# A change to a kernel

A Trainium2 kernel in Tile. Each change is traced through the code before it is run; then its result is given, and at the end why.

## The inputs

The reference program's inputs, by name, type and shape:

~~~text
x: float32 [8, 100, 512]
ctx_2048: float32 [8, 361, 512]
itok_BxS_0_1023: int32 [8, 100]
mask_BxS2_ik0: int32 [8, 361]
mask_BxS2_ff1: float32 [8, 361]
L0_xattn_W_kvc: float32 [512, 128]
L0_xattn_W_dq: float32 [512, 192]
L0_xattn_W_uq: float32 [192, 2048]
L0_xattn_W_qr: float32 [192, 1024]
L0_xattn_W_uk: float32 [128, 2048]
L0_xattn_W_kr: float32 [128, 64]
L0_xattn_W_uv: float32 [128, 2048]
L0_xattn_W_o: float32 [2048, 512]
L0_ffn_router_w: float32 [512, 8]
L0_ffn_gate_up_w: float32 [8, 512, 512]
L0_ffn_down_w: float32 [8, 256, 512]
L0_ffn_shared_gate_w: float32 [512, 256]
L0_ffn_shared_up_w: float32 [512, 256]
L0_ffn_shared_down_w: float32 [256, 512]
L1_xattn_Wq: float32 [512, 512]
L1_xattn_bq: float32 [512]
L1_xattn_Wk: float32 [512, 512]
L1_xattn_bk: float32 [512]
L1_xattn_Wv: float32 [512, 512]
L1_xattn_bv: float32 [512]
L1_xattn_Wo: float32 [512, 512]
L1_xattn_bo: float32 [512]
L1_xattn_ln_gamma: float32 [512]
L1_xattn_ln_beta: float32 [512]
L1_xattn_residual_scale: float32 []
L1_ffn_w1: float32 [2048, 512]
L1_ffn_w2: float32 [512, 2048]
L2_xattn_Wq: float32 [512, 512]
L2_xattn_bq: float32 [512]
L2_xattn_Wk: float32 [512, 512]
L2_xattn_bk: float32 [512]
L2_xattn_Wv: float32 [512, 512]
L2_xattn_bv: float32 [512]
L2_xattn_Wo: float32 [512, 512]
L2_xattn_bo: float32 [512]
L2_ffn_w_gate_up: float32 [4096, 512]
L2_ffn_w_down: float32 [512, 2048]
L3_xattn_Wq: float32 [512, 512]
L3_xattn_bq: float32 [512]
L3_xattn_Wk: float32 [512, 512]
L3_xattn_bk: float32 [512]
L3_xattn_Wv: float32 [512, 512]
L3_xattn_bv: float32 [512]
L3_xattn_Wqf: float32 [64, 32]
L3_xattn_Wkf: float32 [64, 32]
L3_xattn_Wo: float32 [512, 512]
L3_xattn_bo: float32 [512]
L3_ffn_topk_idx: int32 [2, 256, 4]
L3_ffn_topk_weight: float32 [2, 256, 4]
L3_ffn_gate_weight: float32 [16, 352, 512]
L3_ffn_up_weight: float32 [16, 352, 512]
L3_ffn_down_weight: float32 [16, 512, 352]
~~~

## The kernel

This version passes the check below. Parts that the changes do not touch are left out, as marked.

~~~python
from contextlib import ExitStack, contextmanager
import concourse.bass as bass
import concourse.tile as tile
from concourse import mybir
from concourse.masks import make_identity
from concourse._compat import with_exitstack
F32 = mybir.dt.float32
BF16 = mybir.dt.bfloat16
I32 = mybir.dt.int32
AF = mybir.ActivationFunctionType
ALU = mybir.AluOpType
AX = mybir.AxisListType
NB, LQ, D, LK = 8, 100, 512, 361
T = NB * LQ
# ... lines 15 to 17 left out
KD = D // 128
NH = 16
KCH = [(0, 128), (128, 128), (256, 105)]
HD = 32
# ... lines 22 to 34 left out
GQ, GW = 25, 128
NG = LQ // GQ
# ... lines 37 to 40 left out
def decoder_kernel(ctx: ExitStack, tc: tile.TileContext, a: dict, out: bass.AP):
# ... lines 42 to 45 left out
    small = ctx.enter_context(tc.tile_pool(name="small", bufs=4))
    dram = ctx.enter_context(tc.tile_pool(name="dram", bufs=1, space=bass.MemoryType.DRAM))
    psum = ctx.enter_context(tc.tile_pool(name="psum", bufs=4, space=bass.MemoryType.PSUM))
# ... lines 49 to 51 left out
        return psum.tile([128, 2, 512], F32, tag="ps2", name="ps2", bufs=2)
    turn = [0]
    def evac(dst, src):
        turn[0] += 1
        if turn[0] % 2:
            nc.vector.tensor_copy(dst, src)
        else:
            nc.scalar.copy(dst, src)
# ... lines 60 to 68 left out
    def matmul(dst, **args):
        ins = nc.tensor.matmul(dst, **args)
        if pinned[0]:
            tc.keep_in_program_order(ins)
    def transpose(dst, src, unit):
        ins = nc.tensor.transpose(dst, src, unit)
        if pinned[0]:
            tc.keep_in_program_order(ins)
    @contextmanager
    def in_order():
        pinned[0] = True
        yield
        pinned[0] = False
    def mm(dst, pairs):
        for i, (lhsT, rhs) in enumerate(pairs):
            matmul(dst, lhsT=lhsT, rhs=rhs, start=(i == 0), stop=(i == len(pairs) - 1))
    def skewed(items, first, second):
        behind = None
        for item in items:
            got = first(item)
            if behind is not None:
                second(*behind)
            behind = (item, got)
        second(*behind)
# ... lines 93 to 131 left out
    def norm_stats(src, nt, rows=128):
# ... lines 133 to 140 left out
        nc.vector.reciprocal(rstd, rstd)
        return mv, rstd
    def normed(dst, src, stats, t):
        mv, rstd = stats
        nc.vector.tensor_scalar(dst, src[:, t, :], mv[:, t, 0:1], rstd[:, t : t + 1], ALU.subtract, ALU.mult)
    def tile_stats(mv, rstd, src, held=False):
# ... lines 147 to 149 left out
        ins = nc.scalar.activation(rstd, mv[:, 1:2], AF.Sqrt, bias=eps[: src.shape[0]])
        if held:
            tc.keep_in_program_order(ins)
        nc.vector.reciprocal(rstd, rstd)
    def transposed(dst, src, rows):
# ... lines 155 to 159 left out
        evac(dst, p[:, : KD * rows].rearrange("p (k q) -> p k q", k=KD))
    def layer_norm_T(pool, yT, nt=NTT, stats=None, held=False):
# ... lines 162 to 165 left out
        for t, rows in TILES[:nt]:
            tile_stats(mv[:, t, :], rstd[:, t : t + 1], x[:, t, :], held and t == 0)
# ... lines 168 to 174 left out
    def out_to_x(oT, pieces, tiles=TILES):
# ... lines 176 to 184 left out
    def compressed_rows(kcT, cx, w):
# ... lines 186 to 188 left out
        nc.scalar.copy(kcT, p[:, :LK])
# ... lines 190 to 197 left out
    def window_attention():
        NWIN = NB * NG
        HQ = 4
        with ExitStack() as st:
            res = st.enter_context(tc.tile_pool(name="l0", bufs=1))
            wk = res.tile([128, NWIN, 2, GW], F32, name="wk")
# ... lines 204 to 217 left out
            with tc.tile_pool(name="l0s", bufs=1) as sp, tc.tile_pool(name="l0c", bufs=2) as cp, in_order():
# ... lines 219 to 230 left out
                def load_cx(b):
                    cxs[b] = cp.tile([128, KD, LK], F32, name="cx", bufs=3)
                    nc.sync.dma_start(out=cxs[b], in_=a["ctxT"][b])
# ... lines 234 to 239 left out
                def compress(b):
                    compressed_rows(both[:, b, 0, :], cxs.pop(b), w)
# ... lines 242 to 323 left out
                def norm_batches(b0):
                    for b in range(b0, b0 + 4):
                        st6 = small.tile([LQ, 6], F32, name="st")
                        tc.keep_in_program_order(nc.vector.bn_stats(st6, xb[:, b, :]))
                        nc.vector.bn_aggr(mvb[:, b, :], st6)
                    four = slice(b0, b0 + 4)
                    nc.scalar.activation(rstdb[:, four], mvb[:, four, 1], AF.Sqrt, bias=eps[:LQ])
                    nc.vector.reciprocal(rstdb[:, four], rstdb[:, four])
# ... lines 332 to 383 left out
                def hidden(b):
# ... lines 385 to 392 left out
                    tc.keep_in_program_order(
# ... lines 394 to 403 left out
                def windows(b):
                    for g in range(NG):
# ... lines 406 to 413 left out
                        tc.keep_in_program_order(
                            nc.sync.dma_start(out=wk[:, i, :, :], in_=both[:, b, :, bass.ds(v, GW)])
# ... lines 416 to 446 left out
                for b in range(NB):
                    p = ps1()
                    for g in range(NG):
                        transpose(p[:, g * KVC : (g + 1) * KVC], wk[:, b * NG + g, 0, :], ident)
# ... lines 451 to 476 left out
            def project(Q, n):
# ... lines 478 to 483 left out
                def part(h):
                    p = ps2()
                    begun.append((h, p))
                    for i, w in enumerate((w_qa, w_qr)):
                        matmul(p[:, i, :HT], lhsT=w[:, 0, h, :], rhs=qcT[:, 0, toks], start=True, stop=False)
                    if h % 2 == 0:
                        return
                    for h, p in begun:
                        for i, w in enumerate((w_qa, w_qr)):
                            rows = slice(i * R, (i + 1) * R)
                            matmul(p[:, i, :HT], lhsT=w[rows, 1, h, :], rhs=qcT[rows, 1, toks], start=False, stop=True)
                    for h, p in begun:
                        by_g = p[:, :, :HT].rearrange("p i (w q) -> p i w q", q=GQ)
                        nc.scalar.copy(qa[:, :, h, :], by_g[:, 0])
                        nc.vector.tensor_tensor(
                            qr[:, :, h, :], by_g[:, 1], ropeq[:, toks].rearrange("p (w q) -> p w q", q=GQ), ALU.mult
                        )
                    begun.clear()
                return qa, qr, [lambda h=h: part(h) for h in range(HQ)]
            def weigh(b, qa, qr):
                s = ps1()
                for g in range(NG):
                    i, j = b * NG + g, b % 4 * NG + g
                    mm(
                        s[:LQ, g * GW : (g + 1) * GW],
                        [(q[:, j, :, :].rearrange("p h q -> p (h q)"), wk[:, i, m, :]) for m, q in enumerate((qa, qr))],
                    )
                sc = hp.tile([LQ, NG, GW], F32, name="sc")
                nc.vector.scalar_tensor_tensor(
                    sc,
                    hide[:, b * NG : (b + 1) * NG, :],
                    NEG,
                    s[:LQ, :].rearrange("p (g k) -> p g k", g=NG),
                    ALU.mult,
                    ALU.add,
                )
                nmx = small.tile([LQ, NG], F32, name="nmx")
                nc.vector.tensor_reduce(nmx, sc, AX.X, ALU.max, negate=True)
                l = small.tile([LQ, NG], F32, name="l")
                for g in range(NG):
                    nc.scalar.activation(
                        sc[:, g, :], sc[:, g, :], AF.Exp, bias=nmx[:, g : g + 1], accum_out=l[:, g : g + 1]
                    )
                nc.vector.reciprocal(l, l)
                nc.vector.tensor_tensor(sc, sc, l.unsqueeze(2).to_broadcast([LQ, NG, GW]), ALU.mult)
                return sc
            def gather(b, sc):
                pt = ps1()
                for g in range(NG):
                    transpose(pt[:, g * LQ : (g + 1) * LQ], sc[:, g, :], ident[:LQ, :LQ])
                pT = hp.tile([GW, NG, LQ], F32, name="pT")
                evac(pT, pt[:, : NG * LQ].rearrange("p (g q) -> p g q", g=NG))
                p = ps1()
                for g in range(NG):
                    mm(p[:, g * LQ : (g + 1) * LQ], [(kcw[:, b * NG + g, :], pT[:, g, :])])
                evac(
                    oc[:, :, b * LQ : (b + 1) * LQ].rearrange("p h (g q) -> p g h q", g=NG),
                    p[:, : NG * LQ].rearrange("p (g h q) -> p g h q", g=NG, h=HQ),
                )
# ... lines 543 to 571 left out
            for part in coming[2]:
                part()
            late = []
            behind = []
            def settle():
                b, sc = behind.pop()
                while late and late[0][1] * 128 < (b + 1) * LQ:
                    outward(*late.pop(0))
                gather(b, sc)
            for u, (Q, n) in enumerate(units):
                qa, qr, _ = coming
                parts = []
                if u + 1 < len(units):
# ... lines 585 to 587 left out
                    parts = coming[2]
                for j in range(4):
                    b = n * 4 + j
                    sc = weigh(b, qa, qr)
                    if parts:
                        parts[j]()
# ... lines 594 to 607 left out
    def latent_attention():
        scale = scale0
        with ExitStack() as st:
# ... lines 611 to 621 left out
            nc.vector.tensor_scalar(qrope, rope[:, :, :LQ], scale, None, ALU.mult)
            qcT = res.tile([96, 2, T], F32, name="qcT")
            with tc.tile_pool(name="l0y", bufs=1) as yp:
# ... lines 625 to 646 left out
            for b in range(NB):
                cx = hp.tile([128, KD, LK], F32, name="cx", bufs=1)
                nc.sync.dma_start(out=cx, in_=a["ctxT"][b])
# ... lines 650 to 664 left out
                nc.scalar.activation(wbias[:, b, :], kid, AF.Abs, bias=seg[:, b : b + 1])
# ... lines 666 to 669 left out
            for g in range(NH // HG):
# ... lines 671 to 677 left out
                for i in range(HG):
                    cols = slice(i * 128, (i + 1) * 128)
                    qn = hp.tile([128, T], F32, name="qn", bufs=1)
                    for n in range(2):
# ... lines 682 to 687 left out
                        nc.scalar.mul(out=qabs[:, i, toks], in_=p[:, :HT], mul=scale)
                qr = qrz[g % 2]
                for n in range(2):
# ... lines 691 to 697 left out
                    for dst, src, j in ((t1, px, 0), (t2, pr, 1)):
                        nc.vector.tensor_tensor(
                            dst.rearrange("p (b q) -> p b q", q=LQ),
# ... lines 701 to 708 left out
                def weigh(b):
                    toks = slice(b * LQ, (b + 1) * LQ)
                    s = ps2()
                    for i in range(HG):
                        mm(
                            s[:LQ, i, :LK],
                            [(qabs[:, i, toks], kcT[:, b, :]), (qr[:, i, toks], krT[:, b, :])],
                        )
                    sc = hp.tile([LQ, HG, LK], F32, name="sc", bufs=1)
                    nc.vector.tensor_tensor(
                        sc, s[:LQ, :, :LK], wbias[:, b : b + 1, :].to_broadcast([LQ, HG, LK]), ALU.add
                    )
                    nmx = small.tile([LQ, HG], F32, name="nmx")
                    nc.vector.tensor_reduce(nmx, sc, AX.X, ALU.max, negate=True)
                    l = small.tile([LQ, HG], F32, name="l")
                    for i in range(HG):
                        nc.scalar.activation(
                            sc[:, i, :], sc[:, i, :], AF.Exp, bias=nmx[:, i : i + 1], accum_out=l[:, i : i + 1]
                        )
                    nc.vector.reciprocal(l, l)
                    for i in range(HG):
                        nc.vector.tensor_scalar(sc[:, i, :], sc[:, i, :], l[:, i : i + 1], None, ALU.mult)
                    return sc
                def gather(b, sc):
                    toks = slice(b * LQ, (b + 1) * LQ)
                    pT = probs_T(hp, sc)
                    p = ps1()
                    mm(
                        p[:, : HG * LQ],
                        [
                            (kc[:kn, b, c, :], pT[:kn, c, :, :].rearrange("p i q -> p (i q)"))
                            for c, (_, kn) in enumerate(KCH)
                        ],
                    )
                    evac(oc[:, :, toks], p[:, : HG * LQ].rearrange("p (i q) -> p i q", i=HG))
                skewed(range(NB), weigh, gather)
# ... lines 745 to 755 left out
    def probs_T(pool, sc):
# ... lines 757 to 760 left out
        pT = pool.tile([128, 3, 2, LQ], F32, name="pT")
        evac(
            pT[:, 0:2, :, :].rearrange("p c i q -> p i c q"),
            p[:, :, : 2 * LQ].rearrange("p i (c q) -> p i c q", c=2),
        )
        kn = KCH[2][1]
        evac(pT[:kn, 2, :, :], p[:kn, :, 2 * LQ : 3 * LQ])
        return pT
    def gated(pool, dst, rows, gate, up, n):
# ... lines 770 to 778 left out
        nc.vector.tensor_tensor(dst, sg[:rows, :n], pu[:rows, :n], ALU.mult)
    def top2_experts(far_rows, aside, follow):
        NP = NSB // 2
        with ExitStack() as st, in_order():
# ... lines 783 to 788 left out
            def norm():
                with tc.tile_pool(name="f0n", bufs=2) as hp:
# ... lines 791 to 849 left out
            before = res.tile([128, E0, E0], F32, name="before")
# ... lines 851 to 895 left out
            slot = res.tile(shape, F32, name="slot")
# ... lines 897 to 904 left out
            for i in range(K0):
                for dst, src in ((where, slot), (weight, prob)):
                    cand = hp.tile(shape, F32, name="cand")
                    nc.vector.tensor_tensor(cand, at[i], src, ALU.mult)
                    nc.vector.tensor_reduce(dst[:, :, i], cand, AX.X, ALU.add)
# ... lines 910 to 915 left out
            for t, rows in TILES:
                for i in range(K0):
                    y = hp.tile([128, D], F32, name="ys", bufs=2 * NTT)
                    if i:
                        nc.scalar.activation(
                            y, x[:, t, :], AF.Identity, bias=shift[:, t, :], scale=weight[:, t, i : i + 1]
# ... lines 922 to 934 left out
                    for other in sends[:-1]:
                        tc.declare_no_dep(sends[-1].ins, other.ins, reason="each token and choice has its own slot")
# ... lines 937 to 981 left out
            def copies(j):
                own = []
                for h, (engine, copy) in enumerate(
                    ((mybir.EngineType.DVE, nc.vector.tensor_copy), (mybir.EngineType.Activation, nc.scalar.copy))
                ):
                    w = wpool.tile([128, 2048], F32, tag="w", name="w")
                    copy(w.rearrange("p (o k n) -> p o k n", o=1, k=KD), gu[:, bass.ds(expert_of(2 * j + h, engine), 1)])
# ... lines 989 to 1013 left out
            def narrow(j, h0T):
                wd = wds.pop(j)
# ... lines 1016 to 1023 left out
                nc.scalar.dma_start(out=back[j * 128 : (j + 1) * 128], in_=o)
            rows = {j: fetch(j) for j in range(3)}
            own = copies(0)
            for j in range(3):
                load_down(j)
            xT = turned(rows.pop(0))
            h = widen(xT, own)
            xT = turned(rows.pop(1))
            h0T = None
            for j in range(NP):
                if j + 1 < NP:
                    own = copies(j + 1)
                if j:
                    narrow(j - 1, h0T)
                    if j + 2 < NP:
                        load_down(j + 2)
                h0T = flip(h)
                if j + 3 < NP:
                    rows[j + 3] = fetch(j + 3)
                if j + 1 < NP:
                    after = turned(rows.pop(j + 2)) if j + 2 < NP else None
                    h = widen(xT, own)
                    xT = after
                next(aside, None)
            for _ in aside:
                pass
            rst.close()
            narrow(NP - 1, h0T)
            out_to_x(hT, downs, TILES[4:])
            hst.close()
            hp = hst.enter_context(tc.tile_pool(name="f0b", bufs=4, reuse_waits="tile"))
            got = {}
            def ask(t):
                rows = TILES[t][1]
                got[t] = hp.tile([128, K0, D], F32, name="got")
                for i in range(K0):
                    nc.gpsimd.indirect_dma_start(
                        out=got[t][:rows, i, :],
                        out_offset=None,
                        in_=back,
                        in_offset=bass.IndirectOffsetOnAxis(ap=where_i[:rows, t, i : i + 1], axis=0),
                    )
            def receive():
                for t, rows in TILES:
                    g = got.pop(t)
                    for i in range(K0):
                        tc.keep_in_program_order(
                            nc.vector.tensor_tensor(x[:rows, t, :], x[:rows, t, :], g[:rows, i, :], ALU.add)
                        )
                    if t + 4 < NTT:
                        ask(t + 4)
                    yield
            for t in range(4):
                ask(t)
            rest = receive()
            follow(rest)
            for _ in rest:
                pass
    def project_q(res, wq, bq, scale=None, behind=None, held=False):
        qT = res.tile([128, KD, T], F32, name="qT")
        with tc.tile_pool(name="qy", bufs=1) as yp:
            yT = yp.tile([128, KD, T], F32, name="yT")
            layer_norm_T(yp, yT, held=held)
            for n in range(2):
                toks = slice(n * HT, (n + 1) * HT)
                for m in range(KD):
                    p = ps1()
                    mm(p[:, :HT], [(wq[:, k, m * 128 : (m + 1) * 128], yT[:, k, toks]) for k in range(KD)])
                    if scale is None:
                        nc.vector.tensor_scalar(qT[:, m, toks], p[:, :HT], bq[:, m : m + 1], None, ALU.add)
                    else:
                        nc.vector.tensor_scalar(qT[:, m, toks], p[:, :HT], bq[:, m : m + 1], scale, ALU.add, ALU.mult)
                    if behind:
                        behind(qT, n, m)
        return qT
    def kv_pieces(pool, ctxT, b, wk, wv, bk, bv, hv=HD, held=False):
        kT = pool.tile([128, KD, LK], F32, name="kT")
        va = pool.tile([128, 3, NH, hv], F32, name="va")
        if hv > HD:
            nc.gpsimd.memset(va[:, :, :, HD:hv], 1.0)
# ... lines 1104 to 1110 stand in the diff
            mm(p[:kn, :], [(ctxT[:, b, k, k0 : k0 + kn], wv[:, k, :]) for k in range(KD)])
            ins = nc.vector.tensor_tensor(
                va[:kn, c, :, 0:HD],
                p[:kn, :].rearrange("p (h d) -> p h d", d=HD),
                bv[:kn, :].rearrange("p (h d) -> p h d", d=HD),
                ALU.add,
            )
            if held:
                tc.keep_in_program_order(ins)
        parts = []
        for i in range(KD):
            parts.append(lambda i=i: keys(i))
            if i < 3:
                parts.append(lambda i=i: values(i))
        return kT, va, parts
    def context_T(p, rows, va, c, pT, j, first, last):
        for g in range(4):
            matmul(
                p[four_heads(g), j * LQ : (j + 1) * LQ],
                lhsT=va[:rows, c, j * 4 + g, 0:HD],
                rhs=pT(g),
                start=first,
                stop=last,
            )
    def weights_of(name):
        wk, wv, wq, wo = (load_w(a[name][i]).rearrange("p (k n) -> p k n", k=KD) for i in (1, 2, 0, 3))
        return wq, wk, wv, wo
    def add_row_to_x(row):
        for t in range(NTT):
            nc.gpsimd.tensor_tensor(x[:, t, :], x[:, t, :], row, ALU.add)
    HR = float(HD) ** 0.5
    LIM = 50.0
    def load_context(st):
        ctxT = st.enter_context(tc.tile_pool(name="ctx", bufs=1, side="right", reuse_waits="tile")).tile(
            [128, NB, KD, LK], F32, name="ctxT"
        )
        loads = [lambda b=b: nc.sync.dma_start(out=ctxT[:, b, :, :], in_=a["ctxT"][b]) for b in range(NB)]
        return ctxT, loads
    def clipped_begin(ctxT, loads, st, between):
        res = st.enter_context(tc.tile_pool(name="a1p", bufs=1, side="right", reuse_waits="tile"))
        bqk = res.tile([128, 2, KD], F32, name="bqk")
        nc.sync.dma_start(out=bqk, in_=a["a1_bqk"])
        rs = res.tile([128, 1], F32, name="rs")
        nc.sync.dma_start(out=rs, in_=a["a1_rs"].partition_broadcast(128))
        mask_i = res.tile([128, NB, 3], I32, name="mask_i")
        nc.sync.dma_start(out=mask_i, in_=a["mask_ik"])
        bv = load_row(res, "a1_bv")
        loads.pop(0)()
        wq, wk, wv, wo = weights_of("a1_w")
        for load in loads:
            load()
        nc.vector.tensor_scalar(rs, rs, 0.0, 0.3, ALU.max, ALU.min)
        msc = res.tile([128, NB, 3], F32, name="msc")
        mbi = res.tile([128, NB, 3], F32, name="mbi")
        nc.vector.tensor_copy(msc, mask_i)
        nc.vector.tensor_scalar(msc, msc, 0.5, None, ALU.is_gt)
        nc.vector.tensor_scalar(mbi, msc, LIM, -LIM, ALU.mult, ALU.add)
        nc.vector.tensor_scalar(msc, msc, 1.0 / HR, None, ALU.mult)
        kst = st.enter_context(ExitStack())
        kvp = kst.enter_context(tc.tile_pool(name="a1k", bufs=2, side="right", reuse_waits="tile"))
        kv = {0: kv_pieces(kvp, ctxT, 0, wk, wv, bqk[:, 1, :], bv, held=True)}
        for i, part in enumerate(kv[0][2]):
            part()
            if i % 2:
                next(between, None)
# ... lines 1176 to 1182 stand in the diff
        hst = st.enter_context(ExitStack())
        hp = hst.enter_context(tc.tile_pool(name="a1h", bufs=2))
        def weigh(b):
            toks = slice(b * LQ, (b + 1) * LQ)
# ... lines 1187 to 1193 stand in the diff
                pT = hp.tile([128, 4, KD * LQ], F32, name="pT", bufs=6)
                pTs.append(pT)
                s = [ps2(), ps2()]
                for j in range(KD):
                    for g in range(4):
                        rows = four_heads(g)
                        matmul(
                            s[g // 2][:kn, g % 2, j * LQ : (j + 1) * LQ],
                            lhsT=kT[rows, j, k0 : k0 + kn],
                            rhs=qT[rows, j, toks],
                            start=True,
                            stop=True,
# ... lines 1206 to 1214 stand in the diff
                if c < 2 and fillers:
                    fillers.pop(0)()
            return pTs
        def gather(b, pTs):
            _, va, _ = kv.pop(b)
            p, l = ps1(), ps1()
            for c, (_, kn) in enumerate(KCH):
                for g in range(4):
                    matmul(
                        l[four_heads(g), : KD * LQ],
                        lhsT=ones[:kn, 0:HD],
                        rhs=pTs[c][:kn, g, :],
                        start=c == 0,
                        stop=c == 2,
                    )
            for j in range(KD):
                cols = slice(j * LQ, (j + 1) * LQ)
                for c, (_, kn) in enumerate(KCH):
# ... lines 1233 to 1248 stand in the diff
        kst.close()
        tail()
        with tc.tile_pool(name="a1d", bufs=1) as dp:
            bo, gamma, beta = (load_row(dp, n) for n in ("a1_bo", "a1_gamma", "a1_beta"))
            nc.gpsimd.tensor_scalar(bo, bo, rs, None, ALU.mult)
            add_row_to_x(beta)
            delta = dp.tile([128, NTT, D], F32, name="delta")
            nc.gpsimd.memset(delta[:, NTT - 1, :], 0.0)
            for tiles in (TILES[:4], TILES[4:]):
                for t, rows in tiles:
                    p = ps1()
                    mm(p[:rows, :], [(qT[:, k, t * 128 : t * 128 + rows], wo[:, k, :]) for k in range(KD)])
                    nc.vector.scalar_tensor_tensor(
                        delta[:rows, t, :], p[:rows, :], rs[:rows, :], bo[:rows, :], ALU.mult, ALU.add
                    )
                t0 = tiles[0][0]
                mv, rstd = norm_stats(delta[:, t0 : t0 + len(tiles), :], len(tiles))
                for t, rows in tiles:
                    nc.vector.scalar_tensor_tensor(
                        delta[:rows, t, :],
                        delta[:rows, t, :],
                        mv[:rows, t - t0, 0:1],
                        gamma[:rows, :],
                        ALU.subtract,
                        ALU.mult,
                    )
                    nc.vector.scalar_tensor_tensor(
                        x[:rows, t, :],
                        delta[:rows, t, :],
                        rstd[:rows, t - t0 : t - t0 + 1],
                        x[:rows, t, :],
                        ALU.mult,
                        ALU.add,
                    )
    class Ternary:
        def __init__(self, pool, name):
            self.src = a[name]
            self.name = name
            self.sums = const.tile([128, 4], F32, name=f"sum_{name}")
            self.mean = const.tile([128, 1], F32, name=f"mean_{name}")
            self.inv = const.tile([128, 1], F32, name=f"inv_{name}")
            if pool is not None:
                self.room(pool)
        def room(self, pool):
            self.q = pool.tile([128, 4, 2048], BF16, name=f"q_{self.name}")
        def add_up(self, i, spare):
            tc.keep_in_program_order(
                nc.scalar.activation(spare, load_v(self.src[i]), AF.Abs, accum_out=self.sums[:, i : i + 1])
            )
        def average(self):
            s1 = small.tile([128, 1], F32, name="wsum1")
            nc.vector.tensor_reduce(s1, self.sums, AX.X, ALU.add)
            p = ps1()
            mm(p[:, 0:1], [(ones, s1)])
            nc.vector.tensor_scalar(self.mean, p[:, 0:1], 1.0 / (INTER * D), EPS, ALU.mult, ALU.max)
            nc.vector.reciprocal(self.inv, self.mean)
        def quantise(self, i):
            w = load_v(self.src[i])
            nc.vector.tensor_scalar(w, w, self.inv, 1.0, ALU.mult, ALU.min)
            nc.vector.tensor_scalar(w, w, -1.0, MAGIC, ALU.max, ALU.add)
            nc.scalar.activation(self.q[:, i, :], w, AF.Identity, bias=unmagic)
    unmagic = const.tile([128, 1], F32, name="unmagic")
    nc.vector.memset(unmagic, -MAGIC)
    def first_block(ctxT, begun):
        with ExitStack() as st:
            w1 = Ternary(st.enter_context(tc.tile_pool(name="f1q", bufs=1)), "f1_w1")
            w2 = Ternary(None, "f1_w2")
            fillers = [lambda w=w, i=i: w.add_up(i, w1.q[:, i, :]) for w in (w1, w2) for i in range(4)]
            fillers += [w1.average, w2.average] + [lambda i=i: w1.quantise(i) for i in range(4)]
            def tail():
                w2.room(st.enter_context(tc.tile_pool(name="f1r", bufs=1)))
                for i in range(4):
                    w2.quantise(i)
            clipped_attention(ctxT, begun, st, fillers, tail)
            quantised_ffn(w1, w2)
    def quantised_ffn(w1, w2):
        NI = INTER // 128
        q1, q2 = w1.q, w2.q.rearrange("p i (k n) -> p (i k) n", n=D)
        with tc.tile_pool(name="f1h", bufs=2) as hp:
            def quantise(dst, src, rows):
                dst, src = dst[:rows, :], src[:rows, :]
# ... lines 1330 to 1333 left out
                nc.vector.reciprocal(s, amax)
                nc.vector.tensor_scalar(s, s, 127.0, None, ALU.mult)
                nc.vector.tensor_scalar(src, src, s, MAGIC, ALU.mult, ALU.add)
                nc.scalar.activation(dst, src, AF.Identity, bias=unmagic[:rows, :])
                step = small.tile([128, 1], F32, name="step")[:rows, :]
                nc.vector.reciprocal(step, s)
                return step
            def transposed_b(dst, src, nk, rows):
                for k0 in range(0, nk, 8):
# ... lines 1343 to 1350 left out
                    evac(dst[:, k0 : k0 + n, :], p[:, : n * rows].rearrange("p (k q) -> p k q", k=n))
# ... lines 1352 to 1359 left out
            def widen(t, rows, got):
# ... lines 1361 to 1364 left out
                for n in range(4):
                    p = ps1()
                    mm(p[:rows, :], [(yqT[:, k, :rows], q1[:, k, n * 512 : (n + 1) * 512]) for k in range(KD)])
                    nc.scalar.activation(h[:rows, n * 512 : (n + 1) * 512], p[:rows, :], AF.Relu, scale=step[:rows, :])
# ... lines 1369 to 1380 left out
            for i in range(NTT + 2):
                if i < NTT:
                    started[i] = start(i)
                if 0 <= i - 1 < NTT:
                    wide[i - 1] = widen(*TILES[i - 1], started.pop(i - 1))
                if 0 <= i - 2:
                    narrow(*TILES[i - 2], wide.pop(i - 2))
    def softmax_attention(ctxT):
        with ExitStack() as st:
            res = st.enter_context(tc.tile_pool(name="a2", bufs=1))
            wq, wk, wv, wo = weights_of("a2_w")
            bqk = res.tile([128, 2, KD], F32, name="bqk")
            nc.sync.dma_start(out=bqk, in_=a["a2_bqk"])
            bv, bo = load_row(res, "a2_bv"), load_row(res, "a2_bo")
            kvp = st.enter_context(tc.tile_pool(name="a2k", bufs=2))
            kv = {0: kv_pieces(kvp, ctxT, 0, wk, wv, bqk[:, 1, :], bv)}
            for part in kv[0][2]:
                part()
            qT = project_q(res, wq, bqk[:, 0, :], scale=1.0 / float(HD) ** 0.5)
# ... lines 1400 to 1402 left out
            weights, found = {}, {}
            def score(u):
                b, j = units[u]
                kT = kv[b][0]
                s = [ps2(), ps2()]
                for g in range(4):
                    rows = four_heads(g)
                    matmul(
                        s[g // 2][:LQ, g % 2, :LK],
                        lhsT=qT[rows, j, b * LQ : (b + 1) * LQ],
                        rhs=kT[rows, j, :],
# ... lines 1414 to 1418 left out
                for i in range(2):
                    nmx = small.tile([LQ, 2], F32, name="nmx")
                    nc.vector.tensor_reduce(nmx, s[i][:LQ, :, :LK], AX.X, ALU.max, negate=True)
                    for g in range(2):
                        h = i * 2 + g
                        nc.scalar.activation(
                            sc[:, h, :], s[i][:LQ, g, :LK], AF.Exp, bias=nmx[:, g : g + 1], accum_out=l[:, h : h + 1]
                        )
                nc.vector.reciprocal(l, l)
                for h in range(4):
                    nc.vector.tensor_scalar(sc[:, h, :], sc[:, h, :], l[:, h : h + 1], None, ALU.mult)
                weights[u] = sc
            def fill(u):
                b, j = units[u]
                if b + 1 < NB:
                    if j == 0:
                        kv[b + 1] = kv_pieces(kvp, ctxT, b + 1, wk, wv, bqk[:, 1, :], bv)
                    k, v = kv[b + 1][2][0::2], kv[b + 1][2][1::2]
                    for part in ([k[0], k[1]], [k[2], v[0]], [k[3], v[1]], [v[2]])[j]:
                        part()
            def turn_over(u):
                sc = weights.pop(u)
                pT = hp.tile([128, 3, 4, LQ], F32, name="pT")
                for c, (k0, kn) in enumerate(KCH):
# ... lines 1443 to 1445 left out
                    evac(pT[:kn, c, :, :].rearrange("p g q -> p (g q)"), pt[:kn, : 4 * LQ])
                return pT
            def gather(u, pT):
                b, j = units[u]
                if j == 0:
                    found[b] = ps1()
                p, va = found[b], kv[b][1]
                for c, (_, kn) in enumerate(KCH):
                    context_T(p, kn, va, c, lambda g: pT[:kn, c, g, :], j, c == 0, c == 2)
                if j == KD - 1:
                    evac(
                        qT[:, :, b * LQ : (b + 1) * LQ], p[:, : KD * LQ].rearrange("p (j q) -> p j q", j=KD)
                    )
                    del found[b], kv[b]
            with in_order():
# ... lines 1461 to 1463 left out
                for u in range(len(units)):
                    pT = turn_over(u)
                    if u + 2 < len(units):
                        score(u + 2)
                    gather(u, pT)
                    if 2 <= u + 1 < len(units):
                        fill(u + 1)
            out_to_x(qT, [wo[:, k, :] for k in range(KD)])
    def divided(dst, p, eps=None):
        o = p[:LQ, : 8 * HV].rearrange("p (h d) -> p h d", d=HV)
        rl = small.tile([LQ, 8], F32, name="rl")
        if eps is None:
            nc.vector.reciprocal(rl, o[:, :, HD])
        else:
            nc.vector.tensor_scalar(rl, o[:, :, HD], eps, None, ALU.add)
            nc.vector.reciprocal(rl, rl)
        nc.vector.tensor_tensor(
            dst.rearrange("p (h d) -> p h d", d=HD),
            o[:, :, 0:HD],
            rl.unsqueeze(2).to_broadcast([LQ, 8, HD]),
# ... lines 1484 to 1508 left out
    def linear_attention(ctxT, first_done):
        F = 64
        JP = KD // 2
        halves = [slice(i * F, (i + 1) * F) for i in range(2)]
        with ExitStack() as st, in_order():
            res = st.enter_context(tc.tile_pool(name="a3", bufs=1))
            wq, wk, wv, wo = weights_of("a3_w")
            bqk = res.tile([128, 2, KD], F32, name="bqk")
            nc.sync.dma_start(out=bqk, in_=a["a3_bqk"])
            bv, bo = load_row(res, "a3_bv"), load_row(res, "a3_bo")
# ... lines 1519 to 1522 left out
            kvp = st.enter_context(tc.tile_pool(name="a3k", bufs=2))
            def of_head(m, g):
                return feat[four_heads(g), m, g * F : (g + 1) * F]
            kv = {0: kv_pieces(kvp, ctxT, 0, wk, wv, bqk[:, 1, :], bv)}
            for part in kv[0][2][0::2]:
                part()
            qp = res.tile([128, JP, 4, T], F32, name="qp")
            due = []
            def query_features(qT, n, jp):
                toks = slice(n * HT, (n + 1) * HT)
                p = [ps2(), ps2()]
                for g in range(4):
                    for i, part in enumerate(halves):
                        matmul(
                            p[g // 2][part, g % 2, :HT],
                            lhsT=of_head(0, g),
                            rhs=qT[four_heads(g), 2 * jp + i, toks],
# ... lines 1540 to 1544 left out
            def behind(qT, n, m):
                if due:
                    due.pop()()
                if m % 2:
                    due.append(lambda: query_features(qT, n, m // 2))
            qT = project_q(res, wq, bqk[:, 0, :], behind=behind)
# ... lines 1551 to 1554 left out
            def features(b, c):
# ... lines 1556 to 1559 left out
                for j in range(KD):
                    for g in range(4):
                        matmul(
                            s[g // 2][:kn, g % 2, j * F : (j + 1) * F],
                            lhsT=kv[b][0][four_heads(g), j, k0 : k0 + kn],
# ... lines 1565 to 1577 left out
            def sums(b):
                kp, va = kps.pop(b), kv.pop(b)[1]
# ... lines 1580 to 1601 left out
                nc.scalar.copy(sT.rearrange("p i n -> p (i n)"), p)
                return sT
            def turned(sT):
# ... lines 1605 to 1608 left out
                nc.scalar.copy(z.rearrange("p i j n -> p (i j n)"), p)
                return z
            def attend(b, z):
                toks = slice(b * LQ, (b + 1) * LQ)
                p = ps2()
                for m in range(2):
                    for jp in range(JP):
                        for i, part in enumerate(halves):
                            for g in range(4):
                                c0 = (m * JP + jp) * LQ
                                matmul(
                                    p[four_heads(g), i, c0 : c0 + LQ],
                                    lhsT=z[part, m, jp, four_heads(g)],
                                    rhs=qp[part, jp, g, toks],
# ... lines 1623 to 1625 left out
                rl = hp.tile([128, 2, JP * LQ], F32, name="rl")
                nc.vector.tensor_scalar(rl, p[:, :, JP * LQ : 2 * JP * LQ], 1e-8, None, ALU.add)
                nc.vector.reciprocal(rl, rl)
                for i in range(2):
                    nc.vector.tensor_tensor(
                        qT[:, i::2, toks],
                        p[:, i, : JP * LQ].rearrange("p (j q) -> p j q", j=JP),
                        rl[:, i, :].rearrange("p (j q) -> p j q", j=JP),
# ... lines 1634 to 1642 left out
            def out_part(i):
                p = ps1()
                mm(p, [(qT[:, k, NT3 * 128 : NT3 * 128 + 128], w) for k, w in enumerate(woks)])
# ... lines 1646 to 1648 left out
            for b in range(NB + 1):
                if 0 < b < NB:
                    kv[b] = kv_pieces(kvp, ctxT, b, wk, wv, bqk[:, 1, :], bv)
                keys, values = (kv[b][2][0::2], kv[b][2][1::2]) if b < NB else ([], [])
                if b == 0:
                    keys = []
                    values[1:] = [lambda v=values[1:3]: (v[0](), due.pop()(), v[1]())]
                for part in keys[:2]:
                    part()
                if b:
                    sT = sums(b - 1)
                if b == NB - 1:
                    out_to_x(qT, woks, TILES[:NT3])
# ... lines 1662 to 1665 left out
                for part in keys[2:]:
                    part()
                if b:
                    z = turned(sT)
                for c in range(3):
                    if b < NB:
                        features(b, c)
                    for part in values[c : c + 1]:
                        part()
                if b:
                    attend(b - 1, z)
            out_to_x(qT, woks, TILES[NT3 + 1 :])
# ... lines 1678 to 1695 left out
    def route():
        slots = table[: E3 * SLOTS, :].rearrange("(e h p) w -> p e h w", e=E3, h=2)
        shape = [128, NT3, E3]
        with tc.tile_pool(name="rt", bufs=1) as rp:
# ... lines 1700 to 1710 left out
            tc.keep_in_program_order(nc.vector.tensor_copy(idx, idx_i))
# ... lines 1712 to 1723 left out
            for k, hit in enumerate(hits):
                tc.keep_in_program_order(
                    nc.vector.tensor_tensor(hit, eid, idx[:, :, k : k + 1].to_broadcast(shape), ALU.is_equal)
                )
                dst = tmp if k else coef
                nc.vector.tensor_tensor(dst, hit, w_k[:, :, k : k + 1].to_broadcast(shape), ALU.mult)
# ... lines 1730 to 1759 left out
            at = rp.tile(shape, F32, name="at")
            nc.vector.scalar_tensor_tensor(at, eid, float(SLOTS), place, ALU.mult, ALU.add)
            own = rp.tile([128, NT3], F32, name="own")
            tc.keep_in_program_order(nc.vector.tensor_scalar(own, tid, float(E3 * SLOTS), None, ALU.add))
# ... lines 1764 to 1769 left out
            for k, hit in enumerate(hits):
# ... lines 1771 to 1774 left out
                tc.keep_in_program_order(nc.vector.tensor_copy(said[:, :, k, 0], tid))
# ... lines 1776 to 1778 left out
            for k in range(K3):
                for t in range(NT3):
# ... lines 1781 to 1791 left out
                    for t2, other in told[:-1]:
                        if t2 == t:
                            tc.add_manual_dep(
                                told[-1][1].ins,
                                other.ins.name,
                                mybir.DependencyInfo(mybir.DependencyClass.Sync, mybir.DependencyReason.DATA),
                            )
                        else:
                            tc.declare_no_dep(told[-1][1].ins, other.ins, reason="a row is of one token")
    def read_slots(pool):
        slots = table[: E3 * SLOTS, :].rearrange("(e h p) w -> p e h w", e=E3, h=2)
        read = pool.tile([SH, E3, 2, 2], F32, name="read")
        nc.gpsimd.dma_start(out=read, in_=slots)
        tc.keep_in_program_order(nc.vector.tensor_copy(r_row, read[:, :, :, 0]))
# ... lines 1806 to 1811 left out
    def scatter(dst, at, src):
        writes.append(
            nc.gpsimd.indirect_dma_start(
                out=dst, out_offset=bass.IndirectOffsetOnAxis(ap=at, axis=0), in_=src, in_offset=None
            )
        )
        for other in writes[:-1]:
            tc.declare_no_dep(writes[-1].ins, other.ins, reason="each token has its own row")
    def spread_normal():
        tiles = [(t, min(128, T3P - t * 128)) for t in range(NT3 + 1)]
        with tc.tile_pool(name="f3y", bufs=2) as yp:
# ... lines 1823 to 1829 left out
    def routed_experts():
        with ExitStack() as st:
# ... lines 1832 to 1868 left out
            def narrow(e, hT):
# ... lines 1870 to 1897 left out
                tc.declare_no_dep(adds[1].ins, adds[0].ins, reason="an expert's slots have different rows")
            skewed(range(E3), widen, narrow)
        with tc.If(nc.values_load(n_over, min_val=0, max_val=E3 * T3) > 0), ExitStack() as st:
# ... lines 1901 to 1946 left out
    with ExitStack() as later:
        begun = []
        def follow(between):
            ctxT, loads = load_context(later)
            begun.extend((ctxT, clipped_begin(ctxT, loads, first, between)))
# ... lines 1952 to 1954 left out
        ctxT = begun[0]
        softmax_attention(ctxT)
        gated_ffn()
        linear_attention(ctxT, spread_normal)
    routed_experts()
def _layouts(i):
# ... lines 1961 to 1972 left out
    o["ctxT"] = i["ctx_2048"].transpose(0, 2, 1).reshape(NB, KD, 128, LK).transpose(0, 2, 1, 3)
# ... lines 1974 to 2048 left out
def kernel(**inputs):
# ... lines 2050 to 2055 left out
    for name, v in _layouts(inputs).items():
        arrays[f"in_{name}"] = v
        args[name] = nc.dram_tensor(f"in_{name}", v.shape, _mybir.dt.from_np(v.dtype), kind="ExternalInput").ap()
# ... lines 2059 to 2063 left out
~~~

## The check

Each version is built for the chip and then run in the instruction-level simulator with its race detector on. The run must end, and the outputs must be finite and agree with the reference within bounds. A version can fail by a data race, a semaphore race, a deadlock, NaN or inf, wrong values, a read of memory that it has not written, or a refusal by the build. The simulator fills memory that was never written with NaN and refuses most reads of bytes that still belong to an earlier tile. Tile gives a tile its slot at its first write; tiles of one tag take their slots in the order in which the code first writes them, while other ready work may be reordered; a deadlock over slots is found when the kernel is built. The race detector takes semaphore waits and drains, with what follows from them, as order. Queue order serves between TensorE's matmuls and transposes, except in the row-tile case below; on another engine it does not order a compute instruction's write after an earlier compute instruction's read, whatever the distance. It also counts as data races, when nothing orders them, two engines on one PSUM bank and 32-partition quadrant, reads included; two matmuls from different row tiles of one tiling mode into one bank and quadrant; and two Pool instructions in which different Q7 cores both read or both write the same 16 partitions, the cores being counted from each operand's start partition. A wait on an engine's compute instruction covers its earlier compute instructions. Most reads of SBUF or PSUM bytes last written under another tensor's name are refused, padding included.

## Change 1, to the kernel above

~~~diff
--- before.py
+++ after.py
@@ -1104,7 +1104,9 @@
         def keys(m):
             p = ps1()
             mm(p[:, :LK], [(wk[:, k, m * 128 : (m + 1) * 128], ctxT[:, b, k, :]) for k in range(KD)])
-            nc.scalar.activation(kT[:, m, :], p[:, :LK], AF.Identity, bias=bk[:, m : m + 1])
+            ins = nc.scalar.activation(kT[:, m, :], p[:, :LK], AF.Identity, bias=bk[:, m : m + 1])
+            if held:
+                tc.keep_in_program_order(ins)
         def values(c):
             k0, kn = KCH[c]
             p = ps1()
@@ -1176,7 +1178,7 @@
                 next(between, None)
         return wq, wk, wv, wo, bqk, bv, rs, msc, mbi, kst, kvp, kv
     def clipped_attention(ctxT, begun, st, fillers, tail):
-        root = HR
+        root, held = HR, tc.keep_in_program_order
         wq, wk, wv, wo, bqk, bv, rs, msc, mbi, kst, kvp, kv = begun
         res = st.enter_context(tc.tile_pool(name="a1", bufs=1))
         qT = project_q(res, wq, bqk[:, 0, :], held=True)
@@ -1187,7 +1189,7 @@
             kT, _, _ = kv[b]
             parts = []
             if b + 1 < NB:
-                kv[b + 1] = kv_pieces(kvp, ctxT, b + 1, wk, wv, bqk[:, 1, :], bv)
+                kv[b + 1] = kv_pieces(kvp, ctxT, b + 1, wk, wv, bqk[:, 1, :], bv, held=True)
                 parts = list(kv[b + 1][2])
             pTs = []
             for c, (k0, kn) in enumerate(KCH):
@@ -1206,9 +1208,15 @@
                         )
                 for i in range(2):
                     dst = pT[:kn, 2 * i : 2 * i + 2, :]
-                    nc.vector.tensor_scalar(dst, s[i][:kn, :, : KD * LQ], LIM * root, -LIM * root, ALU.min, ALU.max)
-                    nc.scalar.activation(
-                        dst, dst, AF.Exp, bias=mbi[:kn, b, c : c + 1], scale=msc[:kn, b, c : c + 1]
+                    held(
+                        nc.vector.tensor_scalar(
+                            dst, s[i][:kn, :, : KD * LQ], LIM * root, -LIM * root, ALU.min, ALU.max
+                        )
+                    )
+                    held(
+                        nc.scalar.activation(
+                            dst, dst, AF.Exp, bias=mbi[:kn, b, c : c + 1], scale=msc[:kn, b, c : c + 1]
+                        )
                     )
                 for part in parts[c * 3 : (c + 1) * 3]:
                     part()
@@ -1233,16 +1241,19 @@
                     context_T(p, kn, va, c, lambda g: pTs[c][:kn, g, cols], j, c == 0, c == 2)
             l, p = l[:, : KD * LQ], p[:, : KD * LQ]
             rl = hp.tile([128, KD * LQ], F32, name="rl")
-            nc.scalar.copy(rl, l)
-            nc.vector.scalar_tensor_tensor(rl, rl, 1e-8, rl, ALU.mult, ALU.add)
-            nc.vector.reciprocal(rl, rl)
-            nc.vector.tensor_tensor(
-                qT[:, :, b * LQ : (b + 1) * LQ],
-                p.rearrange("p (j q) -> p j q", j=KD),
-                rl.rearrange("p (j q) -> p j q", j=KD),
-                ALU.mult,
-            )
-        skewed(range(NB), weigh, gather)
+            held(nc.scalar.copy(rl, l))
+            held(nc.vector.scalar_tensor_tensor(rl, rl, 1e-8, rl, ALU.mult, ALU.add))
+            held(nc.vector.reciprocal(rl, rl))
+            held(
+                nc.vector.tensor_tensor(
+                    qT[:, :, b * LQ : (b + 1) * LQ],
+                    p.rearrange("p (j q) -> p j q", j=KD),
+                    rl.rearrange("p (j q) -> p j q", j=KD),
+                    ALU.mult,
+                )
+            )
+        with in_order():
+            skewed(range(NB), weigh, gather)
         while fillers:
             fillers.pop(0)()
         hst.close()
~~~

### Trace

1. The diff, hunk by hunk.
 - `keys(m)`: the Activation that evacuates a `ps1` bank into `kT[:, m, :]` (tag kT, pool a1k) is pinned when `held`.
 - `clipped_attention` header: `held` becomes `tc.keep_in_program_order`; `root` is unchanged.
 - `weigh(b)`: `kv_pieces(..., b + 1, ..., held=True)`, which pins the `keys` Activation and also the existing VectorE add in `values`, which writes `va` (tag va, pool a1k, `bufs=2`).
 - `weigh(b)`: the clip (VectorE, `s[i]` in PSUM tag ps2 to pT) and the Exp (ScalarE, pT in place) are pinned.
 - `gather(b)`: the copy to `rl`, the two `rl` operations and the product into `qT` are pinned.
 - `skewed(range(NB), weigh, gather)` moves inside `in_order()`, so every `matmul` there is pinned on TensorE.

2. Operands. No access pattern, dtype, bank or engine changes; each call is the old call wrapped. `clip` still has PSUM input on VectorE and SBUF output; Exp is SBUF to SBUF on ScalarE. Nothing new is illegal and no space is added. `held` inside `clipped_attention` is a function, and the call `kv_pieces(..., held=True)` passes a keyword, so the names do not clash. What remains is ordering against slots.

3. `pinned` state. `in_order()` sets `pinned[0] = True`, yields, then sets it False. Fillers popped inside `weigh` run under it: `average` uses `mm`, so its matmul is pinned too. It reads `s1`, reduced from `self.sums`, and the `add_up` calls come earlier in the fillers list. That gives no backward dependence.

4. pT slots. `pT` has `bufs=6`. `weigh(0)` writes 3, `weigh(1)` writes 3, then `gather(0)` frees 3 before `weigh(2)` writes its first. Program order therefore never needs a seventh. This place closes on `bufs=6`.

5. PSUM ps2. `ps2` has `bufs=2`, and each chunk takes `s = [ps2(), ps2()]`, both slots. Scores of chunk c+1 can be written only after the two clips of chunk c have read theirs. By itself that is in program order: scores c, clips c, scores c+1. This holds provided the VectorE clips can run when their turn comes.

6. kT slots. `kT` is in a1k with `bufs=2`. kT(0) takes slot A before the loop, kT(1) slot B in `weigh(0)`, and kT(2) slot A in `weigh(1)`. The readers of kT(0) are the score matmuls of `weigh(0)`, all earlier. The pinned `keys` Activation therefore waits only backwards. The suspicion closes for kT.

7. va slots. Does `va` have the same lifetime? Its readers are in `gather`: `_, va, _ = kv.pop(b)` and `context_T(p, kn, va, c, ...)`. `skewed` calls `got = first(item)` and only then `second(*behind)`, so the order is weigh(0), weigh(1), gather(0), weigh(2), gather(1), and so on.
 - Before the loop: va(0) is written, slot A. With `hv=HD` the memset is skipped, so the first write of a `va` is the add of `values`.
 - `weigh(0)`: va(1) is written, slot B, which is free.
 - `weigh(1)`: `kv[2]` is made and its `values(0)` writes va(2). Both slots are held: va(0) waits for `gather(0)`, va(1) for `gather(1)`. Slot A is released by the context matmuls of `gather(0)`, later in program order than `weigh(1)`.
 In the earlier version that add was not pinned (`held` defaulted to False) and neither were the matmuls, so the scheduler could place the work of `gather(0)` first. The question is whether the pins close a cycle.

8. VectorE in `weigh(1)`, pinned order. `parts` alternates: keys0, values0, keys1 | values1, keys2, values2 | keys3. Chunk 0 gives clip, clip, then from `parts[0:3]` the add of values(0). Chunk 1 gives clip, clip, then the adds of values(1) and values(2). Chunk 2 gives its two clips. After these come the `rl` operations of `gather(0)`. So the chunk 1 clips stand behind the first write of va(2).

9. TensorE in `weigh(1)`, pinned order: scores of chunk 0, keys0, values0, keys1, scores of chunk 1, values1, keys2, values2, scores of chunk 2, keys3, then the `l` matmuls and `context_T` of `gather(0)`.
 - Scores of chunk 0 run; both clips run; both ps2 slots become free.
 - values0 fills a ps1 bank; its add needs a `va` slot and waits for the `context_T` matmuls of `gather(0)`.
 - Scores of chunk 1 run into both ps2 slots. Their clips are pinned behind the waiting add, so the ps2 slots stay taken.
 - Scores of chunk 2 need ps2 slots, so they wait for the chunk 1 clips.
 - `gather(0)`'s matmuls are pinned behind the chunk 2 scores.

10. The cycle is: first write of va(2) → release of va(0) → `context_T` of `gather(0)` → (TensorE pin) scores of chunk 2 → ps2 slots → clips of chunk 1 → (VectorE pin) first write of va(2). Each edge is a printed line: `bufs=2` on a1k, the order in `skewed`, `bufs=2` on ps2, and the two pins. ps1 banks are not even needed to close it.

11. Could some edge be absent? The add is pinned by `if held: tc.keep_in_program_order(ins)` in `values`, and the clips by `held(nc.vector.tensor_scalar(...))`; both are on VectorE. The matmuls go through `matmul`, which pins when `pinned[0]`. The slots of kT and va are separate tags, so no spare slot can be lent. `reuse_waits="tile"` cannot free va(0) ahead of its readers. `softmax_attention`, also in order, calls `gather(u, pT)` before `fill(u + 1)`, so its old va is released first; that pattern is missing here.

12. Remaining places. `gather`'s own chain, copy to `rl`, VectorE fix, reciprocal, product, follows its data dependences. Data hazards stay with the generated semaphores, and no undeclared access was added, so no race or stale read is visible. ScalarE's pinned keys and Exp add no cycle of their own.

13. Weighing. The cycle is reached at b = 1 on every schedule that honours the pins, before any output exists. It concerns slots, so it should be found as the kernel is built. The forecast is a deadlock.

Verdict before the run: it deadlocks (chance of passing: 4 in 100).

### Result

The version deadlocked.

~~~text
DeadlockException: Deadlock detected!
Tile w_9465 (needed by I-9466, InstDMACopy from kernel.py::62) is waiting for a slot of tag 'w' (without tag= or offset=, a tile's tag is its name) of pool 'w' (bufs=4); all of that tag's slots are held by w_6892, w_6894, w_6898, w_9463.
Tile va_7282 (needed by I-7317, InstTensorTensor from kernel.py::1114) is waiting for a slot of tag 'va' (without tag= or offset=, a tile's tag is its name) of pool 'a1k' (bufs=2); all of that tag's slots are held by va_6918, va_7163.
Tile v_7554 (needed by I-7555, InstDMACopy from kernel.py::66) is waiting for a slot of tag 'v' (without tag= or offset=, a tile's tag is its name) of pool 'v' (bufs=2); all of that tag's slots are held by v_7368, v_7510.
Tile ps2_7372 (needed by I-7374, InstMatmult from kernel.py::70) is waiting for a slot of tag 'ps2' (without tag= or offset=, a tile's tag is its name) of pool 'psum' (bufs=2); all of that tag's slots are held by ps2_7328, ps2_7329.
If the tiles on a line above must be live at the same time, raise bufs= for their tag or give some of them another tag.
  line 2071, in kernel: with _tile.TileContext(nc) as tc:
~~~

## Trying a fix

Step 10 found this cycle. `va_7282`, needed by I-7317 at line 1114, is va(2), refused while `va_6918` and `va_7163` are held; `ps2_7372` is the chunk 2 score tile, behind `ps2_7328` and `ps2_7329`. The repair must write va(2) after `gather(0)` without a third slot.

~~~diff
--- before.py
+++ after.py
@@ -1187,9 +1187,9 @@
         def weigh(b):
             toks = slice(b * LQ, (b + 1) * LQ)
-            kT, _, _ = kv[b]
-            parts = []
+            kT, _, made = kv[b]
+            parts = list(made[1::2]) if b else []
             if b + 1 < NB:
                 kv[b + 1] = kv_pieces(kvp, ctxT, b + 1, wk, wv, bqk[:, 1, :], bv, held=True)
-                parts = list(kv[b + 1][2])
+                parts += kv[b + 1][2][0::2]
             pTs = []
             for c, (k0, kn) in enumerate(KCH):
~~~

`weigh(b)` now writes va(b), after `gather(b - 2)` released its slot and before `gather(b)` reads it; kT(b + 1) stays one batch ahead. Two slots suffice for each, every pin remains, and no space is added. At most seven parts fit the nine places; batch 0 keeps its values from `clipped_begin`. The risk is three values in a row on the ps1 banks, or a second cycle with the pinned fillers. Program order drains both, so a pass is likely. Chance of passing: 85 in 100.

The patched version passed the check.

The run confirms that the order of slot use builds and passes the check; the patched version was not run on a chip. The patch cures the fault and keeps every pin. It gives up computing the values of batch b + 1 during `weigh(b)`, and the alternation of keys and values. "The repair must" is too strong: a third `va` slot would also break this ring, if the space, which is not shown, allowed it.

## Why change 1 failed

The rule, from the message and the code: a slot's release must not depend, through pinned order, data or other slots, on an instruction that waits for that slot. Here the two pins are joined by the wait for the ps2 slots. Before the change the same `skewed` order and `bufs=2` stood, but the add of batch b + 1, the clips and these matmuls were unpinned, so clips and gather could go ahead.

On a chip. The build stops while the instructions are being ordered, so no program exists and nothing reaches a chip.

The trace in hindsight. The forecast was right, and step 10 decided it. Step 11's remark on `softmax_attention` assumes the order of `units`, which is left out, but the ring does not need it. The result settles the doubt whether some edge was absent. That the patched version passes with all the pins in place bears out that, under these pins, the place of the first write of `va` closed the ring.

To carry over. When a change pins evacuations and matmuls in program order, check for each rotating tag whether a reader that frees the old slot comes after the first write of the new tile in program order. If one does, check that no chain of pins, data and other slots makes that reader wait for that write, across engines too.
